# A change to a kernel

A Trainium2 kernel in raw Bass. Each change is traced through the code before it is run; then its result is given, and at the end why.

## The inputs

From the reference program:

~~~python
kernel_name = 'mk_sandwich_d1_jaxref_r8_e0248d'
_drawn_inputs = setup_inputs
def setup_inputs(seed: int=0):
    np.random.seed(seed)
    _w = jnp.asarray
    def _L0_attn_setup():
        import jax, jax.numpy as jnp
        import numpy as np
        B, T, C = (4, 512, 128)
        key = jax.random.key(seed)
        ks = jax.random.split(key, 6)
        s = 1.0 / np.sqrt(C)
        x = jax.random.normal(ks[0], (B, T, C), dtype=jnp.float32)
        Wi = jax.random.uniform(ks[1], (C, C), jnp.float32, -s, s)
        bi = jax.random.uniform(ks[2], (C,), jnp.float32, -s, s)
        Wr = jax.random.uniform(ks[3], (C, C), jnp.float32, -s, s)
        br = jax.random.uniform(ks[4], (C,), jnp.float32, -s, s)
        cap_lambda = jax.random.uniform(ks[5], (1,), jnp.float32, 0.9, 0.999)
        return {'x': x, 'Wi': Wi, 'bi': bi, 'Wr': Wr, 'br': br, 'cap_lambda': cap_lambda}
    _L0_attn_in = _L0_attn_setup()
    def _L0_ffn_setup():
        import jax, jax.numpy as jnp
        import numpy as np
        E = 32
        K = 4
        H = 128
        I = 96
        ROUTED_SCALING_FACTOR = 1.0
        key = jax.random.key(seed)
        k0, k1, k2, k3, k4, k5 = jax.random.split(key, 6)
        return {'hidden_states': jax.random.normal(k0, (1, 256, H), jnp.float32), 'gate_w': jax.random.normal(k1, (E, H), jnp.float32) * 0.02, 'w1': jax.random.normal(k2, (E, H, I), jnp.float32) * 0.02, 'w3': jax.random.normal(k3, (E, H, I), jnp.float32) * 0.02, 'w2': jax.random.normal(k4, (E, I, H), jnp.float32) * 0.02, 'e_bias': jax.random.normal(k5, (E,), jnp.float32) * 0.02}
    _L0_ffn_in = _L0_ffn_setup()
    _d = {'L0_attn_x': _L0_attn_in['x'], 'L0_attn_Wi': _L0_attn_in['Wi'], 'L0_attn_bi': _L0_attn_in['bi'], 'L0_attn_Wr': _L0_attn_in['Wr'], 'L0_attn_br': _L0_attn_in['br'], 'L0_attn_cap_lambda': _L0_attn_in['cap_lambda'], 'L0_ffn_gate_w': _L0_ffn_in['gate_w'], 'L0_ffn_w1': _L0_ffn_in['w1'], 'L0_ffn_w3': _L0_ffn_in['w3'], 'L0_ffn_w2': _L0_ffn_in['w2'], 'L0_ffn_e_bias': _L0_ffn_in['e_bias']}
    _x0 = _d['L0_attn_x']
    _d['L0_attn_x'] = jax.random.normal(jax.random.fold_in(jax.random.key(seed), 1), (16, 256, 128), dtype=_x0.dtype)
    del _x0
    return _d
def setup_inputs(seed=0):
    import zlib
    import numpy as np
    out = dict(_drawn_inputs(seed))
    spreads = {}
    factors = {'L0_attn_br': 4.451}
    for name, (base, spread) in spreads.items():
        noise = np.random.default_rng([zlib.crc32(name.encode()), seed]).standard_normal(out[name].shape)
        drawn = base * np.exp(spread * noise) if base else spread * noise
        out[name] = jnp.asarray(drawn.astype(out[name].dtype))
    for name, factor in factors.items():
        out[name] = (out[name] * factor).astype(out[name].dtype)
    return out
~~~

## The kernel

This version passes the check below. Parts that the changes do not touch are left out, as marked.

~~~python
from contextlib import ExitStack
import concourse.bass as bass
from concourse import mybir
ALU = mybir.AluOpType
ACT = mybir.ActivationFunctionType
AX_X = mybir.AxisListType.X
F32 = mybir.dt.float32
F16 = mybir.dt.float16
U32 = mybir.dt.uint32
I32 = mybir.dt.int32
P = 128
EPS = 1e-5
K = 4
GT = 4
HALVES = 2
SLOTS = 8
BODY = SLOTS // 2
ROUND = 2.0 ** 23
def sandwich_kernel(nc: bass.Bass, x, Wi, bi, Wr, br, cap, gate_w, w1, w3, w2, e_bias, out, xs, ys):
    B, T, C = x.shape
# ... lines 21 to 35 stand in the diff
        def sb(name, shape, dt=F32):
            return ctx.enter_context(nc.sbuf_tensor(name, shape, dt))
        def sem(name):
# ... lines 39 to 44 stand in the diff
        spread_at = [ps_tab[:, 3 * P:3 * P + EX], ps_pos[:, 3 * P + 72:3 * P + 72 + EX]]
        owner_at, moved_at = [ps_tab[0:1, P:2 * P], ps_tab[0:1, 2 * P:3 * P]], [ps_tab[0:1, 2 * P:3 * P], ps_tab[0:1, 3 * P:4 * P]]
        wi_raw, wr_raw, gate_raw = sb("wi_raw", [P, C]), sb("wr_raw", [P, C]), sb("gate_raw", [E, C])
        wiT, wrT, gateT = sb("wiT", [C, P]), sb("wrT", [C, P]), sb("gateT", [C, E])
        w13, w2s = sb("w13", [C, E, 2, I]), sb("w2s", [I, E, C])
        bias_i, bias_r, decay = sb("bias_i", [P, 1]), sb("bias_r", [P, 1]), sb("decay", [P, 6])
        ebias, ebias_half = sb("ebias", [P, E]), sb("ebias_half", [P, E])
        ident, zeros, eps_c = sb("ident", [P, P]), sb("zeros", [P, P]), sb("eps_c", [P, 1])
        before, ones = sb("before", [P, P], F16), sb("ones", [P, P], F16)
# ... lines 54 to 57 left out
        x_sb, xn2_all = sb("x_sb", [P, TILES, C]), sb("xn2_all", [P, TILES, C])
        row_xs, row_ys = sb("row_xs", [P, TILES, K], U32), sb("row_ys", [P, TILES, K], U32)
        val_all, top_rows = sb("val_all", [P, TILES, E]), sb("top_rows", [P, TILES, 8])
        th_all, wt_all = sb("th_all", [P, TILES, E]), sb("wt_all", [P, TILES, K])
        st1, mv1, std1 = sb("st1", [P, TILES, 6]), sb("mv1", [P, TILES, 2]), sb("std1", [P, TILES])
        rstd1, shift1 = sb("rstd1", [P, TILES]), sb("shift1", [P, TILES])
        LOTS = [(0, 1), (1, 2), (2, G)]
        xn, xnT = sb("xn", [P, GT, C]), sb("xnT", [C, GC])
        ti, tr, at, at2, bq = (sb(n, [P, GC]) for n in ("ti", "tr", "at", "at2", "bq"))
        gated, gx, hT = sb("gated", [P, GC]), sb("gx", [P, GC]), sb("hT", [P, GC])
        sth, mvh, stdh = sb("sth", [P, GT, 6]), sb("mvh", [P, GT, 2]), sb("stdh", [P, GT])
        rstdh, shifth, hn = sb("rstdh", [P, GT]), sb("shifth", [P, GT]), sb("hn", [P, GT, C])
        st2, mv2, std2 = sb("st2", [P, GT, 6]), sb("mv2", [P, GT, 2]), sb("std2", [P, GT])
        rstd2, xn2T = sb("rstd2", [P, GT]), sb("xn2T", [C, GC])
# ... lines 72 to 74 left out
        mask = sb("mask", [P, GT, E], F16)
# ... lines 76 to 80 left out
        unpack_all = [sb(f"unpack_all{h}", [P, E]) for h in range(HALVES)]
        expert_of = [sb(f"expert_of{h}", [1, P], I32) for h in range(HALVES)]
        row_of = [sb(f"row_of{h}", [1, P], I32) for h in range(HALVES)]
        steps_of = [sb(f"steps_of{h}", [1, 1], I32) for h in range(HALVES)]
# ... lines 85 to 99 stand in the diff
        s_wexp = sem("s_wexp")
        s_pad = [sem(f"s_pad{h}") for h in range(HALVES)]
        s_const, s_z0, s_setT, s_wT, a_bias, a_soft, v_decay, v_ebias = (sem(n) for n in (
            "s_const", "s_z0", "s_setT", "s_wT", "a_bias", "a_soft", "v_decay", "v_ebias"))
        v_st1, v_var1, a_std1, v_rstd1, v_shift1, a_xn, p_xn, pe_xnT, a_xnT = (sem(n) for n in (
            "v_st1", "v_var1", "a_std1", "v_rstd1", "v_shift1", "a_xn", "p_xn", "pe_xnT", "a_xnT"))
        pe_zi, pe_zr, a_ti, a_tr, a_at, a_at2, a_bq, v_gated, v_gx, v_scan, pe_h = (sem(n) for n in (
            "pe_zi", "pe_zr", "a_ti", "a_tr", "a_at", "a_at2", "a_bq", "v_gated", "v_gx", "v_scan", "pe_h"))
        v_sth, v_varh, a_stdh, v_rstdh, v_shifth, a_hn, v_x1 = (sem(n) for n in (
            "v_sth", "v_varh", "a_stdh", "v_rstdh", "v_shifth", "a_hn", "v_x1"))
        v_st2, v_var2, a_std2, v_rstd2, v_xn2, pe_x2T, a_x2T, pe_logit, a_th = (sem(n) for n in (
            "v_st2", "v_var2", "a_std2", "v_rstd2", "v_xn2", "pe_x2T", "a_x2T", "pe_logit", "a_th"))
        v_biased, v_top, v_left, v_mask, pe_pos, v_val, v_seen, v_rowf, v_row = (sem(n) for n in (
            "v_biased", "v_top", "v_left", "v_mask", "pe_pos", "v_val", "v_seen", "v_rowf", "v_row"))
        pe_cnt, v_nblk, pe_cum, v_owner, pe_tab, pe_own, v_tab, v_unpack = (sem(n) for n in (
            "pe_cnt", "v_nblk", "pe_cum", "v_owner", "pe_tab", "pe_own", "v_tab", "v_unpack"))
        v_quot, v_upto = sem("v_quot"), sem("v_upto")
        v_ysm, v_ysv, v_yst, v_ysrow = sem("v_ysm"), sem("v_ysv"), sem("v_yst"), sem("v_ysrow")
        v_weigh, v_wt = sem("v_weigh"), sem("v_wt")
        s_scat = [sem(f"s_scat{h}") for h in range(HALVES)]
        s_xb = [[sem(f"s_xb{h}_{u}") for u in range(SLOTS)] for h in range(HALVES)]
        s_ys = [[sem(f"s_ys{h}_{i}") for i in range(BODY)] for h in range(HALVES)]
# ... lines 122 to 130 stand in the diff
                eng.wait_ge(s, n)
        def wait_apart(eng, s, n):
            if not isinstance(n, int):
                eng.to_reg(n)
            eng.wait_ge(s_const, 2)
            eng.wait_ge(s, n)
        def real(g):
# ... lines 138 to 146 stand in the diff
                eng.load(regs, table[0:1, bass.ds(at, n)])
                return [eng.snap(r, min_val=0, max_val=top) for r in regs]
# ... lines 149 to 153 left out
        def _(sp):
            def load_x(g):
                sp.dma_start(x_sb[:, g * GT:(g + 1) * GT, :], x_rows[:, g * GT:(g + 1) * GT, :]).then_inc(s_x[g], 16)
            with nc.allow_non_contiguous_dma(reason="one bias per channel"):
                sp.dma_start(decay[:, 0:1], cap.rearrange("(a b) -> a b", a=1).to_broadcast([P, 1])).then_inc(s_cap, 16)
                load_x(0)
                sp.dma_start(wi_raw[:], Wi).then_inc(s_wi, 16)
                sp.dma_start(wr_raw[:], Wr).then_inc(s_wr, 16)
                sp.dma_start(bias_i[:], bi.rearrange("(p a) -> p a", a=1)).then_inc(s_small, 16)
                sp.dma_start(bias_r[:], br.rearrange("(p a) -> p a", a=1)).then_inc(s_small, 16)
                sp.dma_start(gate_raw[:], gate_w).then_inc(s_gate, 16)
                load_x(1)
                sp.dma_start(ebias[:], e_bias.rearrange("(a b) -> a b", a=1).to_broadcast([P, E])).then_inc(s_ebias, 16)
            for g in range(2, G):
                load_x(g)
            sp.wait_ge(s_const, 2)
            for h in range(HALVES):
                sp.dma_start(xs[h][0:E * REGION, :].rearrange("(e r) c -> r e c", r=REGION)[0:P, :, :],
# ... lines 172 to 186 stand in the diff
                    sp.dma_start(xb[:, u, :], xs[h][bass.ds(r, P), :]).then_inc(s_xb[h][u], 16)
                def step(q):
                    rows = eight(row_of[h], q * SLOTS + SLOTS, top)
                    for i in range(BODY):
                        sp.wait_ge(b_xT[h], q * BODY + i + 1)
                        for u in (2 * i, 2 * i + 1):
                            load(rows[u], u)
                rows = eight(row_of[h], 0, top)
                for u in range(SLOTS):
                    if h and u % 2 == 0:
                        wait_apart(sp, b_xT[h - 1], most_before * BODY + 2 * BODY + 1 + u // 2)
                    load(rows[u], u)
                with sp.Fori(0, most + 2) as q:
                    step(q)
                return most
# ... lines 202 to 209 stand in the diff
        def _(pool):
            pool.memset(eps_c[:], EPS)
# ... lines 212 to 220 left out
            pool.memset(zeros[:], 0.0).then_inc(s_const, 1)
# ... lines 222 to 236 left out
            pool.affine_select(out=tri[:], in_=tri[:], compare_op=ALU.is_ge, fill=0.0, base=0,
                               pattern=[[1, EX]], channel_multiplier=-1).then_inc(s_z0, 1)
            pool.wait_ge(s_z0, 8)
            pool.memset(in_total[E:EX, :], 0.0).then_inc(s_z0, 1)
            pool.wait_ge(s_z0, 9)
            pool.memset(round_up[E:EX, :], float((P - 1) * P)).then_inc(s_z0, 1)
            pool.wait_ge(s_z0, 10)
            pool.memset(expert_c[E:EX, :], float(E - 1)).then_inc(s_z0, 1)
            pool.wait_ge(s_z0, 11)
            pool.memset(region_c[E:EX, :], float(E * REGION + P + (P - 1) * P)).then_inc(s_z0, 1)
            pool.wait_ge(s_z0, 12)
            pool.tensor_copy(base[:], base_f[:]).then_inc(s_const, 1)
            for g in range(1, G - 1):
                pool.wait_ge(v_rstd1, min(g, 2) + 1)
# ... lines 251 to 258 stand in the diff
                        pool.indirect_dma_start(
                            out=xs[h], out_offset=bass.IndirectOffsetOnAxis(ap=row_xs[:, j, k:k + 1], axis=0),
                            in_=xn2_all[:, j, :], in_offset=None).then_inc(s_scat[h], 16)
            for h in range(HALVES):
                steps = steps_value(pool, h)
# ... lines 264 to 276 stand in the diff
                for j in range(GT):
                    ins = act.activation(out[:, j, :], source(j), ACT.Identity, bias=shift[:, j:j + 1], scale=rstd[:, j:j + 1])
                return ins
            def std_x(n):
                act.wait_ge(v_var1, LOTS[n][1])
                at = slice(LOTS[n][0] * GT, LOTS[n][1] * GT)
                act.activation(std1[:, at], mv1[:, at, 1], ACT.Sqrt, bias=eps_c[:]).then_inc(a_std1, 1)
            def std_h(g):
                act.wait_ge(v_varh, g + 1)
                act.activation(stdh[:], mvh[:, :, 1], ACT.Sqrt, bias=eps_c[:]).then_inc(a_stdh, 1)
            def gate_r(g):
                act.wait_ge(pe_zr, g + 1)
                act.activation(tr[:], ps_zr[:], ACT.Tanh, bias=bias_r[:], scale=0.5).then_inc(a_tr, 1)
# ... lines 290 to 313 left out
            def norm_x(g):
                act.wait_ge(v_shift1, min(g, 1) + 1)
                at = slice(g * GT, (g + 1) * GT)
# ... lines 317 to 382 left out
            most = [steps_value(act, 0)]
            act.preload_act_table(ACT.Silu)
            def slot(h, t, i, on):
# ... lines 386 to 390 left out
                if on[1]:
                    act.wait_ge(b_gu[h], t)
                    act.activation(silu[:, o, :, :], ps_gu[o][:, 0:4 * I].rearrange(
                        "t (b w i) -> t b w i", b=2, w=2)[:, :, 0, :], ACT.Silu).then_inc(b_silu[h], 1)
                if on[2]:
                    act.wait_ge(b_aT[h], t - 1)
                    act.copy(aT[:, p, :, :].rearrange("i b t -> i (b t)"), ps_aT[p][0:I, 0:2 * P]).then_inc(b_aTc[h], 1)
                if on[4]:
                    act.wait_ge(b_yc[h], t - 3)
                    act.dma_start(ys[h][bass.ds((t - 4) * (2 * P), 2 * P), :].rearrange("(b p) c -> p b c", p=P),
                                  yb[:, i, :, :]).then_inc(s_ys[h][i], 16)
# ... lines 402 to 441 stand in the diff
                for j in range(GT):
                    ins = dve.bn_stats(st[:, j, :], source(j))
                return ins
            def aggregate(st, mv):
                for j in range(GT):
                    ins = dve.bn_aggr(mv[:, j, :], st[:, j, :])
                return ins
            def shift(out, mv, r):
                return dve.scalar_tensor_tensor(out=out[:], in0=mv[:, :, 0], scalar=-1.0, in1=r[:], op0=ALU.mult, op1=ALU.mult)
            def best(e):
                dve.wait_ge(a_th, e + 1)
                dve.scalar_tensor_tensor(out=biased[:, :, 0:E], in0=th_all[:, e * GT:(e + 1) * GT, :], scalar=0.5,
                                         in1=ebias_half[:].unsqueeze(1).to_broadcast([P, GT, E]),
                                         op0=ALU.mult, op1=ALU.add).then_inc(v_biased, 1)
                dve.wait_ge(v_biased, e + 1)
                for j in range(GT):
                    ins = dve.max(top[:, j, 0, :], biased[:, j, 0:E])
                ins.then_inc(v_top, 1)
            def take_out(e):
                dve.wait_ge(v_top, e + 1)
                for j in range(GT):
                    ins = dve.match_replace(left[:, j, :], top[:, j, :, 0:K], biased[:, j, :], -3e38)
                ins.then_inc(v_left, 1)
            def chosen(e):
# ... lines 466 to 472 stand in the diff
                    dve.tensor_scalar(seen[eh][:, 0:E], rows_at[:, GT, :], 1.0 / P, None, ALU.mult).then_inc(v_seen, 1)
            def rows_cast(e):
                dve.wait_ge(v_val, e + 1)
                for j in range(e * GT, (e + 1) * GT):
                    ins = dve.max(top_rows[:, j, :], val_all[:, j, :])
                ins.then_inc(v_rowf, 1)
                dve.wait_ge(v_rowf, e + 1)
                dve.tensor_copy(row_xs[:, e * GT:(e + 1) * GT, :], top_rows[:, e * GT:(e + 1) * GT, 0:K]).then_inc(v_row, 1)
            def stats_x(g):
                dve.wait_ge(s_x[g], 16)
                bn(lambda j: tile(g * GT + j), st1[:, g * GT:(g + 1) * GT, :]).then_inc(v_st1, 1)
            def spread_x(g):
                dve.wait_ge(v_st1, g + 1)
                at = slice(g * GT, (g + 1) * GT)
                aggregate(st1[:, at, :], mv1[:, at, :]).then_inc(v_var1, 1)
            def inverse_x(n):
                at = slice(LOTS[n][0] * GT, LOTS[n][1] * GT)
                dve.wait_ge(a_std1, n + 1)
                dve.reciprocal(rstd1[:, at], std1[:, at]).then_inc(v_rstd1, 1)
            def shift_x(n):
                at = slice(LOTS[n][0] * GT, LOTS[n][1] * GT)
# ... lines 494 to 589 left out
            def tables(h, part):
                if part == 0:
                    dve.wait_ge(pe_cnt, h + 1)
                    dve.tensor_scalar(quot[:], small_at[h][0:EX, 0:1], round_up[:], 1.0 / P, ALU.add, ALU.mult).then_inc(v_quot, 1)
                    dve.tensor_tensor(cnt_row[:], small_at[h][0:EX, 0:1], region_c[:], ALU.add)
                    dve.wait_ge(v_quot, h + 1)
                    dve.tensor_scalar(nblk[:], quot[:], ROUND, -ROUND, ALU.add, ALU.add).then_inc(v_nblk, 1)
                if part == 1:
                    dve.wait_ge(pe_cum, h + 1)
                    dve.tensor_copy(upto[:], small_at[h][0:EX, 1:2])
                    dve.tensor_tensor(first[:], small_at[h][0:EX, 1:2], nblk[:], ALU.subtract)
                    dve.scalar_tensor_tensor(out=unpack[:], in0=small_at[h][0:EX, 1:2], scalar=-float(P), in1=cnt_row[:],
                                             op0=ALU.mult, op1=ALU.add)
                    dve.tensor_scalar(steps_f[:], small_at[h][0:1, 2:3], SLOTS / 2 - 0.5, 1.0 / SLOTS, ALU.add,
                                      ALU.mult).then_inc(v_upto, 1)
                    dve.wait_ge(v_upto, 2 * h + 1)
                    dve.tensor_scalar(below[:], block_no[:], upto[:], None, ALU.is_lt)
                    dve.tensor_scalar(spread[:], ident[0:EX, 0:EX], unpack[:], None, ALU.mult)
                    dve.tensor_scalar(steps_of[h][:], steps_f[:], ROUND, -ROUND - 3.0, ALU.add, ALU.add).then_inc(v_upto, 1)
                    dve.wait_ge(v_upto, 2 * h + 2)
                    dve.scalar_tensor_tensor(out=owner[:], in0=block_no[:], scalar=first[:], in1=below[:],
                                             op0=ALU.is_ge, op1=ALU.mult).then_inc(v_owner, 1)
                if part == 2:
                    dve.wait_ge(pe_own if h == 0 else pe_tab, h + 1)
                    dve.tensor_copy(unpack_all[h][:], spread_at[h][:, 0:E]).then_inc(v_unpack, 1)
                if part == 3 or h == 0 and part == 2:
                    dve.wait_ge(pe_own, h + 1)
# ... lines 617 to 639 stand in the diff
                    dve.wait_ge(v_row, g + 1)
                    dve.tensor_tensor(hot[:], val_all[:, tiles, :].unsqueeze(2).to_broadcast([P, GT, K, E]),
                                      top_rows[:, tiles, 0:K].unsqueeze(3).to_broadcast([P, GT, K, E]),
                                      ALU.is_equal).then_inc(v_weigh, 1)
                if part == 1:
                    dve.wait_ge(v_weigh, 6 * g + 1)
                    dve.tensor_tensor(picked[:], hot[:], th_all[:, tiles, :].unsqueeze(2).to_broadcast([P, GT, K, E]),
                                      ALU.mult).then_inc(v_weigh, 1)
                if part == 2:
                    dve.wait_ge(v_weigh, 6 * g + 2)
                    dve.tensor_reduce(wsel[:], picked[:], AX_X, ALU.add).then_inc(v_weigh, 1)
# ... lines 651 to 693 left out
            inverse_x(2)
            shift_x(2)
# ... lines 696 to 703 stand in the diff
                if on[1]:
                    dve.wait_ge(b_silu[h], t)
                    dve.tensor_tensor(act_a[:, o, :, :], silu[:, o, :, :], ps_gu[o][:, 0:4 * I].rearrange(
                        "t (b w i) -> t b w i", b=2, w=2)[:, :, 1, :], ALU.mult).then_inc(b_act[h], 1)
                if on[3]:
# ... lines 709 to 712 left out
                    dve.tensor_copy(yb[:, (i + 1) % BODY, :, :].rearrange("t b c -> t (b c)"),
                                    ps_y[o][:, 0:2 * P]).then_inc(b_yc[h], 1)
# ... lines 715 to 801 stand in the diff
            pe.wait_ge(s_wi, 16)
            pe.transpose(ps_tab[:, 0:P], wi_raw[:], ident[:])
            pe.wait_ge(s_wr, 16)
            pe.transpose(ps_tab[:, P:2 * P], wr_raw[:], ident[:])
# ... lines 806 to 815 stand in the diff
                for i in range(GT):
                    pe.matmul(rows[:, i + 1:GT + 1, :], ones[:], mask[:, i:i + 1, :].to_broadcast([P, GT - i, E]),
                              start=False, stop=False)
                pe.matmul(rows[:, 0:GT, :], ones[:], base[:].unsqueeze(1).to_broadcast([P, GT, E]), start=False, stop=False)
                ins = pe.matmul(rows[:, 0:GT, :], before[:], mask[:], start=False, stop=True)
                ins.then_inc(pe_pos, 1)
# ... lines 822 to 875 left out
            def second():
# ... lines 877 to 880 left out
                positions(0)
                gate_r(2)
# ... lines 883 to 889 stand in the diff
                    pe.matmul(small_at[h][0:EX, 1:2], tri[:], nblk[:], start=True, stop=True)
                    pe.matmul(small_at[h][0:1, 2:3], nblk[:], in_total[:], start=True, stop=True).then_inc(pe_cum, 1)
                if part == 2:
                    pe.wait_ge(v_owner, h + 1)
                    pe.matmul(spread_at[h], ones_ex[:], spread[:], start=True, stop=True).then_inc(pe_tab, 1)
                if part == 3 or h == 0 and part == 2:
                    ge(pe, v_unpack, 2 * h)
                    pe.matmul(owner_at[h], expert_c[:], owner[:], start=True, stop=True)
                    pe.matmul(moved_at[h], unpack[:], owner[:], start=True, stop=True).then_inc(pe_own, 1)
            step(-1)
            step(0)
# ... lines 901 to 911 stand in the diff
                    tables(1, 3)
            pe.wait_ge(a_ti, G)
            pe.wait_ge(a_tr, G)
            pe.wait_ge(a_hn, G)
            pe.wait_ge(a_th, G)
# ... lines 917 to 919 left out
            most = [steps_value(pe, 0)]
            def expert(i, b):
                return pe.snap(experts[i % BODY][b], min_val=0, max_val=E - 1)
            def slot(h, t, q, i, on):
# ... lines 924 to 944 left out
                if on[3]:
# ... lines 946 to 950 left out
                    for b in range(2):
                        ins = pe.matmul(ps_y[o][:, b * P:(b + 1) * P], aT[:, o, b, :],
                                        w2s[:, bass.ds(expert(i - 3, b), 1), :].rearrange("i a c -> i (a c)"),
                                        start=True, stop=True)
                    ins.then_inc(b_y[h], 1)
# ... lines 956 to 970 stand in the diff
    import numpy as _np
    import concourse.bacc as _bacc
# ... lines 973 to 986 left out
    for kind, rows in (("xs", (experts + 1) * (tokens + P)), ("ys", blocks * P)):
# ... lines 988 to 991 left out
~~~

## The check

Each version is built for the chip and then run in the instruction-level simulator with its race detector on. The run must end, and the outputs must be finite and agree with the reference within bounds. A version can fail by a data race, a semaphore race, a deadlock, NaN or inf, wrong values, a read of memory that it has not written, or a refusal by the build. The simulator fills memory that was never written with NaN and refuses most reads of bytes that still belong to an earlier tile.

## Change 1, to the kernel above

~~~diff
--- before.py
+++ after.py
@@ -21,15 +21,17 @@
     E, _, I = w1.shape
     TILES = B * T // P
     G = TILES // GT
-    GH = G // HALVES
-    TH = TILES // HALVES
+    GR = G - 1
+    FIRST = [0, GR // 2, GR]
+    T0 = [FIRST[h] * GT for h in range(HALVES)]
+    TH = [(FIRST[h + 1] - FIRST[h]) * GT for h in range(HALVES)]
     GC = GT * P
     SEQ = T
-    REGION = TH * P + P
+    REGION = TILES // HALVES * P + P
     MAX_BLOCKS = ys[0].shape[0] // P
-    FIXED = TH * K // 2 - BODY
+    FIXED = [n * K // 2 - BODY for n in TH]
     EX = E + 1
-    assert C == P and GC % SEQ == 0 and FIXED % BODY == 0 and EX <= P
+    assert C == P and GC % SEQ == 0 and all(n % BODY == 0 for n in FIXED) and EX <= P
     x_rows = x.rearrange("b t c -> (b t) c").rearrange("(n p) c -> p n c", p=P)
     out_rows = out.rearrange("b t c -> (b t) c").rearrange("(n p) c -> p n c", p=P)
     with ExitStack() as ctx:
@@ -39,6 +41,7 @@
             return ctx.enter_context(nc.semaphore(name))
         bank = [ctx.enter_context(nc.psum_tensor(f"bank{i}", [P, 512], F32)) for i in range(8)]
         ps_xnT, ps_zi, ps_zr, ps_h, ps_x2T, ps_logit, ps_pos, ps_tab = bank
+        ps_dg, ps_du, ps_dy = bank[0:2], bank[2:4], bank[4:6]
         ps_xbT, ps_gu, ps_aT, ps_y = (bank[2 * i:2 * i + 2] for i in range(4))
         rows_at = ps_pos[:, 2 * P:2 * P + (GT + 1) * E].rearrange("p (j e) -> p j e", e=E)
         small_at = [ps_tab[:, 0:3], ps_pos[:, 3 * P + 64:3 * P + 67]]
@@ -85,15 +88,19 @@
         xb = sb("xb", [P, SLOTS, C])
         xbT, yb = sb("xbT", [C, 2, 2, P]), sb("yb", [P, BODY, 2, C])
         silu, act_a, aT = sb("silu", [P, 2, 2, I]), sb("act_a", [P, 2, 2, I]), sb("aT", [I, 2, 2, P])
-        ys_shift, ys_top = sb("ys_shift", [P, TH, E]), sb("ys_top", [P, TH, 8])
+        ys_shift, ys_top = sb("ys_shift", [P, max(TH), E]), sb("ys_top", [P, max(TH), 8])
         hot, picked = sb("hot", [P, GT, K, E], F16), sb("picked", [P, GT, K, E])
         wsel, wscore = sb("wsel", [P, GT, K]), sb("wscore", [P, GT, K])
         wsum, winv = sb("wsum", [P, GT]), sb("winv", [P, GT])
-        yk = [sb(f"yk{h}", [P, TH, K, C]) for h in range(HALVES)]
-        mix = [sb("mix", [P, GT, C]), xn, hn]
+        yk = [sb(f"yk{h}", [P, TH[h], K, C]) for h in range(HALVES)]
+        gate_e, act_e = [ti, tr], [at, at2]
+        acc = gx[:].rearrange("p (j c) -> p j c", j=GT)
+        comb, share, dsum, dinv = sb("comb", [P, GT, E]), sb("share", [P, GT, E]), sb("dsum", [P, GT]), sb("dinv", [P, GT])
         xn_all = yk[1][:].rearrange("p j k c -> p (j k) c")
-        st3, mv3, std3, rstd3 = sb("st3", [P, GT, 6]), sb("mv3", [P, 2, GT, 2]), sb("std3", [P, 2, GT]), sb("rstd3", [P, 2, GT])
-        shift3 = sb("shift3", [P, 2, GT])
+        st3, mv3, std3 = sb("st3", [P, GT, 6]), sb("mv3", [P, TILES, 2]), sb("std3", [P, TILES])
+        rstd3, shift3 = sb("rstd3", [P, TILES]), sb("shift3", [P, TILES])
+        LAST = [(0, 3), (3, 5), (5, 6), (GR, G), (6, 7)]
+        ORDER = [0, 1, 2, 3, 4, 5, GR, 6]
         s_wi, s_wr, s_gate, s_small = sem("s_wi"), sem("s_wr"), sem("s_gate"), sem("s_small")
         s_cap, s_ebias = sem("s_cap"), sem("s_ebias")
         s_x = [sem(f"s_x{g}") for g in range(G)]
@@ -122,9 +129,10 @@
         b_xT, b_xc, b_gu, b_silu, b_act, b_aT, b_aTc, b_y, b_yc = (
             [sem(f"{n}{h}") for h in range(HALVES)] for n in (
                 "b_xT", "b_xc", "b_gu", "b_silu", "b_act", "b_aT", "b_aTc", "b_y", "b_yc"))
-        s_yk, s_last = [sem(f"s_yk{g}") for g in range(G - 1)], [sem(f"s_last{k}") for k in range(K)]
-        l_mix, a_first, c_ve, c_std, c_rstd, c_shift, a_last, c_fin = (sem(n) for n in (
-            "l_mix", "a_first", "c_ve", "c_std", "c_rstd", "c_shift", "a_last", "c_fin"))
+        s_yk = [sem(f"s_yk{g}") for g in range(GR)]
+        a_first, c_sum, c_ve, c_std, c_rstd, c_shift, a_last, c_fin = (sem(n) for n in (
+            "a_first", "c_sum", "c_ve", "c_std", "c_rstd", "c_shift", "a_last", "c_fin"))
+        d_gu, d_silu, d_act, d_y, d_acc, v_comb = (sem(n) for n in ("d_gu", "d_silu", "d_act", "d_y", "d_acc", "v_comb"))
         s_out = sem("s_out")
         def ge(eng, s, n):
             if not isinstance(n, int) or n > 0:
@@ -138,9 +146,14 @@
             return g is not None and 0 <= g < G
         def tile(t):
             return x_sb[:, t, :]
+        def half(g):
+            return int(g >= FIRST[1])
+        def gathered(g):
+            h = half(g)
+            return yk[h][:, g * GT - T0[h]:(g + 1) * GT - T0[h], :, :]
         def steps_value(eng, h):
             eng.wait_ge(v_tab, h + 1)
-            return eng.value_load(steps_of[h][0:1, 0:1], min_val=TH * K // SLOTS - 3, max_val=MAX_BLOCKS // SLOTS - 3)
+            return eng.value_load(steps_of[h][0:1, 0:1], min_val=TH[h] * K // SLOTS - 3, max_val=MAX_BLOCKS // SLOTS - 3)
         def rows_loader(eng, name, n):
             regs = [eng.alloc_register(f"{name}{i}") for i in range(n)]
             def load(table, at, top):
@@ -172,15 +185,15 @@
                              zeros[:].unsqueeze(1).to_broadcast([P, E, C])).then_inc(s_pad[h], 16)
                 sp.dma_start(xs[h][E * REGION + P:E * REGION + P + SLOTS * P, :].rearrange("(n p) c -> p n c", p=P),
                              zeros[:].unsqueeze(1).to_broadcast([P, SLOTS, C])).then_inc(s_pad[h], 16)
-                sp.dma_start(ys[h].rearrange("(n p) c -> p n c", p=P)[:, TH * K:, :],
-                             zeros[:].unsqueeze(1).to_broadcast([P, MAX_BLOCKS - TH * K, C])).then_inc(s_pad[h], 16)
+                sp.dma_start(ys[h].rearrange("(n p) c -> p n c", p=P)[:, TH[h] * K:, :],
+                             zeros[:].unsqueeze(1).to_broadcast([P, MAX_BLOCKS - TH[h] * K, C])).then_inc(s_pad[h], 16)
             sp.dma_start(w13[:, :, 0, :], w1.rearrange("e h i -> h e i")).then_inc(s_wexp, 16)
             sp.dma_start(w13[:, :, 1, :], w3.rearrange("e h i -> h e i")).then_inc(s_wexp, 16)
             sp.dma_start(w2s[:], w2.rearrange("e i h -> i e h")).then_inc(s_wexp, 16)
             eight = rows_loader(sp, "row", SLOTS)
             def blocks(h, most_before):
                 sp.wait_ge(s_pad[h], 48)
-                sp.wait_ge(s_scat[h], 16 * TH * K)
+                sp.wait_ge(s_scat[h], 16 * TH[h] * K)
                 most = steps_value(sp, h)
                 top = (E + 1) * REGION - P
                 def load(r, u):
@@ -202,8 +215,8 @@
             most_before = None
             for h in range(HALVES):
                 most_before = blocks(h, most_before)
-            for g in range(G):
-                sp.wait_ge(c_fin, g + 1)
+            for n, g in enumerate(ORDER):
+                sp.wait_ge(c_fin, n + 1)
                 sp.dma_start(out_rows[:, g * GT:(g + 1) * GT, :], x_sb[:, g * GT:(g + 1) * GT, :]).then_inc(s_out, 16)
             sp.wait_ge(s_out, 16 * G)
         @block.gpsimd
@@ -251,8 +264,8 @@
                 for t in range(g * GT, (g + 1) * GT):
                     ins = pool.tensor_scalar(xn_all[:, t, :], tile(t), mv1[:, t, 0:1], rstd1[:, t:t + 1], ALU.subtract, ALU.mult)
                 ins.then_inc(p_xn, 1)
-            for g in range(G):
-                h = g // GH
+            for g in range(GR):
+                h = half(g)
                 pool.wait_ge(v_row, g + 1)
                 for j in range(g * GT, g * GT + GT):
                     for k in range(K):
@@ -264,13 +277,13 @@
                 for i in range(BODY):
                     wait_apart(pool, s_ys[h][i], steps * 16 + 48)
                 pool.wait_ge(v_ysrow, h + 1)
-                for g in range(h * GH, h * GH + GH):
+                for g in range(FIRST[h], FIRST[h + 1]):
                     for k in range(K):
                         for j in range(g * GT, g * GT + GT):
                             pool.indirect_dma_start(
-                                out=yk[h][:, j - h * TH, k, :], out_offset=None, in_=ys[h],
+                                out=yk[h][:, j - T0[h], k, :], out_offset=None, in_=ys[h],
                                 in_offset=bass.IndirectOffsetOnAxis(ap=row_ys[:, j, k:k + 1], axis=0),
-                            ).then_inc(s_last[k] if g == G - 1 else s_yk[g], 16)
+                            ).then_inc(s_yk[g], 16)
         @block.scalar
         def _(act):
             def norm(out, source, rstd, shift):
@@ -402,40 +415,57 @@
             for h in range(HALVES):
                 if h:
                     most.append(steps_value(act, 1))
-                for t in range(FIXED):
+                for t in range(FIXED[h]):
                     slot(h, t, t % BODY, stages(t))
-                with act.Fori(FIXED // BODY - 1, most[h] + 2) as q:
+                with act.Fori(FIXED[h] // BODY - 1, most[h] + 2) as q:
                     for i in range(BODY):
                         slot(h, q * BODY + BODY + i, i, stages())
                 for t in range(4):
                     slot(h, most[h] * BODY + 3 * BODY + t, t, stages(left=t))
-            def first_choice(g):
-                h, b = int(g >= GH), g % 3
+            def weighted(g, j):
                 act.wait_ge(v_wt, g + 1)
-                if g >= 3:
-                    act.wait_ge(c_fin, g - 2)
-                if g == G - 1:
-                    act.wait_ge(s_last[0], 16 * GT)
-                else:
-                    act.wait_ge(s_yk[g], 16 * GT * K)
+                act.wait_ge(s_yk[g], 16 * GT * K)
+                for k in range(K):
+                    row = gathered(g)[:, j, k, :]
+                    ins = act.activation(row, row, ACT.Identity, scale=wt_all[:, g * GT + j, k:k + 1])
+                if j == GT - 1:
+                    ins.then_inc(a_first, 1)
+            def root_last(n):
+                at = slice(LAST[n][0] * GT, LAST[n][1] * GT)
+                act.wait_ge(c_ve, [3, 5, 6, 7, 8][n])
+                act.activation(std3[:, at], mv3[:, at, 1], ACT.Sqrt, bias=eps_c[:]).then_inc(c_std, 1)
+            def norm_last(g, n):
+                act.wait_ge(c_shift, n + 1)
                 for j in range(GT):
                     t = g * GT + j
-                    ins = act.activation(mix[b][:, j, :], yk[h][:, t - h * TH, 0, :], ACT.Identity, scale=wt_all[:, t, 0:1])
-                ins.then_inc(a_first, 1)
-            def norm_last(g):
-                b = g % 3
-                act.wait_ge(c_shift, g + 1)
-                for j in range(GT):
-                    ins = act.activation(mix[b][:, j, :], mix[b][:, j, :], ACT.Identity,
-                                         bias=shift3[:, g % 2, j:j + 1], scale=rstd3[:, g % 2, j:j + 1])
+                    ins = act.activation(gathered(g)[:, j, 0, :], gathered(g)[:, j, 0, :], ACT.Identity,
+                                         bias=shift3[:, t:t + 1], scale=rstd3[:, t:t + 1])
                 ins.then_inc(a_last, 1)
-            for g in range(G):
-                first_choice(g)
-                if g:
-                    norm_last(g - 1)
-                act.wait_ge(c_ve, g + 1)
-                act.activation(std3[:, g % 2, :], mv3[:, g % 2, :, 1], ACT.Sqrt, bias=eps_c[:]).then_inc(c_std, 1)
-            norm_last(G - 1)
+            def between(e):
+                if e < 16:
+                    weighted(e // 4, e % 4)
+                elif e == 16:
+                    root_last(0)
+                elif e < 20:
+                    norm_last(e - 17, 0)
+                elif e < 28:
+                    weighted(e // 4 - 1, e % 4)
+                elif e == 28:
+                    root_last(1)
+                elif e < 31:
+                    norm_last(e - 26, 1)
+            for e in range(E):
+                act.wait_ge(d_gu, e + 1)
+                ge(act, d_act, e - 1)
+                act.activation(gate_e[e % 2][0:I, :], ps_dg[e % 2][0:I, :], ACT.Silu).then_inc(d_silu, 1)
+                between(e)
+            for j in range(GT):
+                weighted(6, j)
+            root_last(2)
+            root_last(3)
+            norm_last(5, 2)
+            root_last(4)
+            norm_last(6, 4)
         @block.vector
         def _(dve):
             def bn(source, st):
@@ -466,7 +496,7 @@
                 dve.wait_ge(v_left, e + 1)
                 dve.tensor_tensor(mask[:], left[:, :, 0:E], biased[:, :, 0:E], ALU.not_equal).then_inc(v_mask, 1)
             def rows(e):
-                eh = int(e >= GH)
+                eh = half(e)
                 dve.wait_ge(pe_pos, e + 1)
                 dve.tensor_tensor(val_all[:, e * GT:(e + 1) * GT, :], rows_at[:, 0:GT, :], mask[:], ALU.mult).then_inc(v_val, 1)
                 with nc.allow_low_precision(reason="128ths of counts up to 2048 are exact"):
@@ -617,23 +647,24 @@
                     dve.tensor_copy(expert_of[h][:], owner_at[h])
                     dve.tensor_tensor(row_of[h][:], moved_at[h], block_row[:], ALU.add).then_inc(v_tab, 1)
             def packed_rows(h, part):
-                tiles = slice(h * TH, (h + 1) * TH)
+                n = TH[h]
+                tiles = slice(T0[h], T0[h] + n)
                 if part == 0:
                     dve.wait_ge(v_unpack, h + 1)
-                    dve.scalar_tensor_tensor(out=ys_shift[:], in0=val_all[:, tiles, :], scalar=0.0,
-                                             in1=unpack_all[h][:].unsqueeze(1).to_broadcast([P, TH, E]),
+                    dve.scalar_tensor_tensor(out=ys_shift[:, 0:n, :], in0=val_all[:, tiles, :], scalar=0.0,
+                                             in1=unpack_all[h][:].unsqueeze(1).to_broadcast([P, n, E]),
                                              op0=ALU.is_gt, op1=ALU.mult).then_inc(v_ysm, 1)
                 if part == 1:
                     dve.wait_ge(v_ysm, h + 1)
-                    dve.tensor_tensor(ys_shift[:], val_all[:, tiles, :], ys_shift[:], ALU.subtract).then_inc(v_ysv, 1)
-                if part in (2, 3, 4, 5):
+                    dve.tensor_tensor(ys_shift[:, 0:n, :], val_all[:, tiles, :], ys_shift[:, 0:n, :], ALU.subtract).then_inc(v_ysv, 1)
+                if part in (2, 3, 4, 5) and (part - 2) * GT < n:
                     dve.wait_ge(v_ysv, h + 1)
                     for j in range((part - 2) * GT, (part - 1) * GT):
                         ins = dve.max(ys_top[:, j, :], ys_shift[:, j, :])
                     ins.then_inc(v_yst, 1)
                 if part == 6:
-                    dve.wait_ge(v_yst, 4 * h + 4)
-                    dve.tensor_copy(row_ys[:, tiles, :], ys_top[:, :, 0:K]).then_inc(v_ysrow, 1)
+                    dve.wait_ge(v_yst, FIRST[h + 1])
+                    dve.tensor_copy(row_ys[:, tiles, :], ys_top[:, 0:n, 0:K]).then_inc(v_ysrow, 1)
             def weigh(g, part):
                 tiles = slice(g * GT, (g + 1) * GT)
                 if part == 0:
@@ -696,8 +727,8 @@
             second()
             for s in range(2, G + 1):
                 step(s)
-                if GH + 2 <= s < GH + 5:
-                    tables(0, s - GH - 2)
+                if FIRST[1] + 2 <= s < FIRST[1] + 5:
+                    tables(0, s - FIRST[1] - 2)
             most = [steps_value(dve, 0)]
             def slot(h, t, stored, i, on):
                 o = 1 - i % 2
@@ -715,87 +746,139 @@
             def weights(n):
                 for part in ((n % 4,) if n % 4 < 3 else range(3, 7)):
                     weigh(n // 4, part)
+            def shares(part):
+                if part == 0:
+                    dve.tensor_scalar(share[:], th_all[:, GR * GT:, :], 0.5, 0.5, ALU.mult, ALU.add).then_inc(v_comb, 1)
+                if part == 1:
+                    dve.wait_ge(v_comb, 1)
+                    dve.wait_ge(v_mask, G)
+                    dve.tensor_tensor(comb[:], share[:], mask[:], ALU.mult).then_inc(v_comb, 1)
+                    dve.wait_ge(v_comb, 2)
+                    dve.tensor_reduce(dsum[:], comb[:], AX_X, ALU.add).then_inc(v_comb, 1)
+                if part == 2:
+                    dve.wait_ge(v_comb, 3)
+                    dve.reciprocal(dinv[:], dsum[:]).then_inc(v_comb, 1)
+                    dve.wait_ge(v_comb, 4)
+                    dve.tensor_tensor(share[:], comb[:], dinv[:].unsqueeze(2).to_broadcast([P, GT, E]),
+                                      ALU.mult).then_inc(v_comb, 1)
             def ahead(t):
-                if t == 3:
-                    rows(G - 1)
                 if t in (5, 7, 9):
                     tables(1, (t - 5) // 2)
                 if t == 10:
                     tables(1, 3)
             def aside(h, t):
                 if h:
-                    if t < 6:
-                        packed_rows(1, t + 1)
-                    elif t < 4 * G - 9:
-                        weights(t + 9)
+                    if t < 7:
+                        packed_rows(1, t)
+                    else:
+                        weights(t)
                 elif t == 0:
-                    best(G - 1)
+                    best(GR)
                 elif t == 1:
-                    take_out(G - 1)
-                    chosen(G - 1)
+                    take_out(GR)
+                    chosen(GR)
                 elif t == 2:
                     packed_rows(0, 0)
                 elif t == 3:
-                    rows_cast(G - 1)
+                    shares(0)
                 elif t < 10:
                     packed_rows(0, t - 3)
-                elif t == 12:
-                    packed_rows(1, 0)
-                elif t > 12:
+                elif t < 13:
+                    if t > 10:
+                        shares(t - 10)
+                else:
                     weights(t - 13)
             for h in range(HALVES):
                 if h:
                     most.append(steps_value(dve, 1))
-                for t in range(FIXED):
+                for t in range(FIXED[h]):
                     if h and 3 <= t < 3 + BODY:
                         wait_apart(dve, s_ys[0][t - 3], most[0] * 16 + 48)
                     slot(h, t, max(0, (t - 7) // BODY + 1), t % BODY, stages(t))
                     aside(h, t)
-                with dve.Fori(FIXED // BODY - 1, most[h] + 2) as q:
+                with dve.Fori(FIXED[h] // BODY - 1, most[h] + 2) as q:
                     for i in range(BODY):
                         slot(h, q * BODY + BODY + i, q + (i + 1) // BODY, i, stages())
                 for t in range(3):
                     slot(h, most[h] * BODY + 3 * BODY + t, most[h] + 2, t, stages(left=t))
-            def inverse(g):
-                dve.wait_ge(c_std, g + 1)
-                dve.reciprocal(rstd3[:, g % 2, :], std3[:, g % 2, :]).then_inc(c_rstd, 1)
-            def shift_last(g):
-                dve.wait_ge(c_rstd, g + 1)
-                dve.scalar_tensor_tensor(out=shift3[:, g % 2, :], in0=mv3[:, g % 2, :, 0], scalar=-1.0,
-                                         in1=rstd3[:, g % 2, :], op0=ALU.mult, op1=ALU.mult).then_inc(c_shift, 1)
+            def sums(g, n):
+                rows = gathered(g)
+                if n == 0:
+                    dve.wait_ge(a_first, g + 1)
+                    dve.scalar_tensor_tensor(out=rows[:, :, 0:2, :], in0=rows[:, :, 0:2, :], scalar=1.0, in1=rows[:, :, 2:4, :],
+                                             op0=ALU.mult, op1=ALU.add).then_inc(c_sum, 1)
+                if n == 1:
+                    dve.wait_ge(c_sum, 3 * g + 1)
+                    dve.scalar_tensor_tensor(out=rows[:, :, 0, :], in0=rows[:, :, 0, :], scalar=1.0, in1=rows[:, :, 1, :],
+                                             op0=ALU.mult, op1=ALU.add).then_inc(c_sum, 1)
+                if n == 2:
+                    dve.wait_ge(c_sum, 3 * g + 2)
+                    bn(lambda j: rows[:, j, 0, :], st3).then_inc(c_sum, 1)
+                if n == 3:
+                    dve.wait_ge(c_sum, 3 * g + 3)
+                    aggregate(st3, mv3[:, g * GT:(g + 1) * GT, :]).then_inc(c_ve, 1)
+            def inverse_last(n):
+                at = slice(LAST[n][0] * GT, LAST[n][1] * GT)
+                dve.wait_ge(c_std, n + 1)
+                dve.reciprocal(rstd3[:, at], std3[:, at]).then_inc(c_rstd, 1)
+                dve.wait_ge(c_rstd, n + 1)
+                shift(shift3[:, at], mv3[:, at, :], rstd3[:, at]).then_inc(c_shift, 1)
             def add_last(g):
                 dve.wait_ge(a_last, g + 1)
-                dve.tensor_tensor(x_sb[:, g * GT:(g + 1) * GT, :], mix[g % 3][:], x_sb[:, g * GT:(g + 1) * GT, :],
+                dve.tensor_tensor(x_sb[:, g * GT:(g + 1) * GT, :], gathered(g)[:, :, 0, :], x_sb[:, g * GT:(g + 1) * GT, :],
                                   ALU.add).then_inc(c_fin, 1)
-            def combine(g, h):
-                b = g % 3
-                dve.wait_ge(a_first, g + 1)
-                for k in range(1, K):
-                    if g == G - 1:
-                        dve.wait_ge(s_last[k], 16 * GT)
-                    if k > 1:
-                        dve.wait_ge(l_mix, g * K + k - 1)
-                    for j in range(GT):
-                        t = g * GT + j
-                        ins = dve.scalar_tensor_tensor(out=mix[b][:, j, :], in0=yk[h][:, t - h * TH, k, :],
-                                                       scalar=wt_all[:, t, k:k + 1], in1=mix[b][:, j, :],
+            def between(e):
+                if 4 <= e < 20:
+                    sums(e // 4 - 1, e % 4)
+                if 24 <= e:
+                    sums(e // 4 - 2, e % 4)
+                if e == 17:
+                    inverse_last(0)
+                if 19 <= e < 22:
+                    add_last(e - 19)
+                if e == 29:
+                    inverse_last(1)
+                if e >= 30:
+                    add_last(e - 27)
+            def gather_in(e):
+                dve.wait_ge(d_y, e + 1)
+                ge(dve, d_acc, e)
+                for j in range(GT):
+                    y = ps_dy[e % 2][:, j * C:(j + 1) * C]
+                    if e == 0:
+                        ins = dve.tensor_scalar(acc[:, j, :], y, share[:, j, e:e + 1], None, ALU.mult)
+                    else:
+                        ins = dve.scalar_tensor_tensor(out=acc[:, j, :], in0=y, scalar=share[:, j, e:e + 1], in1=acc[:, j, :],
                                                        op0=ALU.mult, op1=ALU.add)
-                    ins.then_inc(l_mix, 1)
-                    if k == 1 and g:
-                        inverse(g - 1)
-                    if k == 2 and g:
-                        shift_last(g - 1)
-                dve.wait_ge(l_mix, g * K + K - 1)
-                bn(lambda j: mix[b][:, j, :], st3).then_inc(l_mix, 1)
-                if g:
-                    add_last(g - 1)
-                dve.wait_ge(l_mix, g * K + K)
-                aggregate(st3, mv3[:, g % 2, :, :]).then_inc(c_ve, 1)
-            for g in range(G):
-                combine(g, int(g >= GH))
-            inverse(G - 1)
-            shift_last(G - 1)
-            add_last(G - 1)
+                ins.then_inc(d_acc, 1)
+            dve.wait_ge(v_comb, 5)
+            for e in range(E):
+                dve.wait_ge(d_silu, e + 1)
+                ge(dve, d_y, e - 1)
+                dve.tensor_tensor(act_e[e % 2][0:I, :], gate_e[e % 2][0:I, :], ps_du[e % 2][0:I, :], ALU.mult).then_inc(d_act, 1)
+                if e:
+                    gather_in(e - 1)
+                between(e)
+            gather_in(E - 1)
+            dve.wait_ge(d_acc, E)
+            bn(lambda j: acc[:, j, :], st3).then_inc(d_acc, 1)
+            dve.wait_ge(d_acc, E + 1)
+            aggregate(st3, mv3[:, GR * GT:, :]).then_inc(c_ve, 1)
+            sums(6, 0)
+            sums(6, 1)
+            inverse_last(2)
+            sums(6, 2)
+            sums(6, 3)
+            inverse_last(3)
+            add_last(5)
+            for j in range(GT):
+                t = GR * GT + j
+                ins = dve.tensor_scalar(acc[:, j, :], acc[:, j, :], mv3[:, t, 0:1], rstd3[:, t:t + 1], ALU.subtract, ALU.mult)
+            ins.then_inc(d_acc, 1)
+            dve.wait_ge(d_acc, E + 2)
+            dve.tensor_tensor(x_sb[:, GR * GT:, :], acc, x_sb[:, GR * GT:, :], ALU.add).then_inc(c_fin, 1)
+            inverse_last(4)
+            add_last(6)
         @block.tensor
         def _(pe):
             pe.wait_ge(s_const, 2)
@@ -806,10 +889,10 @@
             pe.wait_ge(s_gate, 16)
             pe.transpose(ps_tab[:, 2 * P:2 * P + E], gate_raw[:], ident[0:E, 0:E]).then_inc(s_setT, 1)
             def positions(g):
-                h = g // GH
+                h = half(g)
                 pe.wait_ge(v_mask, g + 1)
                 ge(pe, v_val, g)
-                if g % GH:
+                if g not in FIRST:
                     pe.wait_ge(v_seen, g)
                 rows = rows_at
                 pe.matmul(rows, ones[:], seen[h][:, 0:E].unsqueeze(1).to_broadcast([P, GT + 1, E]), start=True, stop=False)
@@ -883,7 +966,7 @@
                 turn_h(1)
             def tables(h, part):
                 if part == 0:
-                    pe.wait_ge(v_seen, (h + 1) * GH)
+                    pe.wait_ge(v_seen, FIRST[h + 1])
                     pe.matmul(small_at[h][0:EX, 0:1], seen[h][:], ones[:, 0:1], start=True, stop=True).then_inc(pe_cnt, 1)
                 if part == 1:
                     pe.wait_ge(v_nblk, h + 1)
@@ -901,11 +984,9 @@
             second()
             for s in range(2, G + 1):
                 step(s)
-                if GH + 1 <= s < GH + 4:
-                    tables(0, s - GH - 1)
+                if FIRST[1] + 1 <= s < FIRST[1] + 4:
+                    tables(0, s - FIRST[1] - 1)
             def ahead(t):
-                if t == 3:
-                    positions(G - 1)
                 if t in (5, 7, 9):
                     tables(1, (t - 5) // 2)
                 if t == 10:
@@ -956,15 +1037,27 @@
             for h in range(HALVES):
                 if h:
                     most.append(steps_value(pe, 1))
-                for t in range(FIXED):
+                for t in range(FIXED[h]):
                     if h and t == 3:
                         wait_apart(pe, b_yc[0], most[0] * BODY + 3 * BODY)
                     slot(h, t, t // BODY, t % BODY, stages(t))
-                with pe.Fori(FIXED // BODY - 1, most[h] + 2) as q:
+                with pe.Fori(FIXED[h] // BODY - 1, most[h] + 2) as q:
                     for i in range(BODY):
                         slot(h, q * BODY + BODY + i, q + 1, i, stages())
                 for t in range(BODY):
                     slot(h, most[h] * BODY + 3 * BODY + t, most[h] + 3, t, stages(left=t))
+            for e in range(E + 1):
+                if e < E:
+                    ge(pe, d_act, e - 1)
+                    pe.matmul(ps_dg[e % 2][0:I, :], w13[:, e, 0, :], xn2T[:], start=True, stop=True)
+                    pe.matmul(ps_du[e % 2][0:I, :], w13[:, e, 1, :], xn2T[:], start=True, stop=True).then_inc(d_gu, 1)
+                if e:
+                    pe.wait_ge(d_act, e)
+                    ge(pe, d_acc, e - 2)
+                    for j in range(GT):
+                        ins = pe.matmul(ps_dy[(e - 1) % 2][:, j * C:(j + 1) * C], act_e[(e - 1) % 2][0:I, j * P:(j + 1) * P],
+                                        w2s[:, e - 1, :], start=True, stop=True)
+                    ins.then_inc(d_y, 1)
 _INS = ["L0_attn_x", "L0_attn_Wi", "L0_attn_bi", "L0_attn_Wr", "L0_attn_br", "L0_attn_cap_lambda",
         "L0_ffn_gate_w", "L0_ffn_w1", "L0_ffn_w3", "L0_ffn_w2", "L0_ffn_e_bias"]
 def kernel(**inputs):
~~~

### Trace

1. Hunks in order.
- Constants: `GR`=7, `FIRST`=[0,3,7], `T0`=[0,12], `TH`=[12,16], `FIXED`=[20,28]; `REGION` stays 16·128+128=2176.
- PSUM aliases: `ps_dg` banks 0-1, `ps_du` banks 2-3, `ps_dy` banks 4-5.
- Buffers: `yk[0]` shrinks and `mix` goes. `gate_e`=ti/tr, `act_e`=at/at2 and `acc`=gx alias old ones; `comb`, `share`, `dsum`, `dinv` are new; `mv3/std3/rstd3/shift3` are per tile.
- Semaphores: `c_sum`, `d_*`, `v_comb` added; `s_last`, `l_mix` removed.
- Halves: `steps_value`, zero pads, scatter counts and gathers use the new bounds; output goes in `ORDER`.
- ACT, DVE and PE: a new combine, and group 7 computed densely over 32 experts. `positions(7)`, `rows(7)`, `rows_cast(7)` removed; `tables(0,·)` one step earlier.

2. Space. `yk[0]` loses 4·4·128·4 = 8192 bytes per partition and `mix` 2048. The additions are two 512-byte tiles, two of 16 bytes and a few hundred bytes of statistics. The total falls.

3. Block loops. For half 0 the fewest blocks are 12·4=48; `steps_f` gives (48+3.5)/8=6.44, rounded to 6, minus 3 = 3. `min_val` = 48//8-3 = 3, which agrees. `FIXED[0]`=20 covers t=0..19, then `Fori(4, 5)` at least runs t=20..23: 24 pairs, 48 blocks. The tails start at 3·4+12=24. Each `s_ys[0][i]` gets most+3 stores, matching `most*16+48`. Half 1 gives min 5, 28 slots, `Fori(6, ≥7)`. Both close.

4. Scatter counts. Pool runs g=0..6 with `half(g)`: 3·16=48 DMAs on `s_scat[0]` and 64 on `s_scat[1]`; SP waits 16·48 and 16·64. Gathers run over `range(FIRST[h], FIRST[h+1])`, index `j - T0[h]` 0..11 and 0..15, 16 DMAs per `s_yk[g]`, waited in full at 256. The Trainium skill's DMA page says only the full count proves all data landed when DMAs share a semaphore; the wait takes the full count.

5. Do all aside parts still run? Half 0: t=4..9 gives `packed_rows(0, 1..6)`. Part 5 is skipped because 12<12 is false, so `v_yst` is 3 = `FIRST[1]`. Half 1 adds four, giving 7 = `FIRST[2]`. `weights(t-13)` for t=13..19 gives n=0..6, and `weights(t)` for t=7..27 gives n=7..27. That is 28 values, four per group for groups 0..6, with no gap.

6. Does removal of `positions(7)` take away an ordering for bank 6? It waited on `v_val` 7 before the block phase used `ps_y[0]`. A `ps_y` write needs aT, which needs `b_act` from DVE, and the `b_act` instruction follows `rows(6)` on the DVE queue. `tables(1,0)` waits `v_seen` `FIRST[2]`=7 itself. `positions(3)` starts the new half: `if g not in FIRST` skips the wait and `seen[1]` is untouched until `rows(3)`, which waits `pe_pos` 4. `tables(0,·)` keeps its distance from the group it needs (before: s=5 with v_seen 4; now s=4 with v_seen 3). The bodies of `step` are left out, so only this offset is established.

7. Router weights of group 7. `chosen(7)` at t=1 writes `mask`. The last PE reader of `mask` is `positions(6)`, whose `pe_pos` 7 `rows(6)` awaited. `shares(0)` at t=3 follows `best(7)`, which waited `a_th` 8. `shares(1)` and `(2)` run at t=11 and 12: `v_comb` 1, then 2, 3, then 4, 5, each RAW waited. `share` is rewritten only after wait 4, so `comb`'s read of it is finished. The formula 0.5·th+0.5, masked and divided by its sum, is sigmoid weighting.

8. Dense start: can PE write banks 0..5 while the block phase still reads them? PE's last `ps_y` matmul consumes the last aT copy, so `b_aTc` is final. That copy follows the final `b_act`, which follows the last silu read of `ps_gu`, and gu needed the last xbT copy. Bank 0-5 readers are therefore finished. The waits sit in left-out lines, but the chain is the data dependence. `xn2T` last holds group 7, and `w13` was awaited for the blocks. Operands: lhsT [128,96], rhs [128,512], output [96,512], exactly one bank.

9. Dense ring, e=0, 1, 2, 31.
- PE e=0: gu(0). e=1: gu(1) in banks 1 and 3, then `d_act` 1, dy(0) in bank 4.
- PE e=2: waits `d_act` 1 before reusing banks 0 and 2. DVE's act(0) followed `d_silu` 1, so both readers are done. dy(2) at PE e=3 waits `d_acc` 1 before bank 4 is reused.
- DVE e: `ge(d_y, e-1)` protects `act_e[e%2]` from dy(e-2). ACT `ge(d_act, e-1)` protects `gate_e`.
- `gather_in(e-1)` waits `d_y` e, posted in PE iteration e, which needs `d_act` e and `d_acc` e-2, both already posted. No cycle; e=31 and the trailing PE iteration 32 follow the same form.
- The four dy matmuls use disjoint columns, each with `start=True, stop=True`. The PSUM page says a start clears bits, not data, and nothing accumulates here.

10. Old contents of ti, tr, at, at2, gx. Their last readers belong to group 7's attention, upstream of `a_hn` and `a_th`; DVE and PE both passed later events. `acc` is written whole at e=0 by `tensor_scalar`.

11. Can the interleaved combine deadlock? `a_first` 1 comes from ACT e=3, awaited by DVE e=4. `c_ve` 3 comes from DVE e=15, awaited by ACT e=16. DVE e=17 waits `c_std` 1 (ACT e=16). ACT e=17 issues its silu before `norm_last(0,0)`, so DVE e=17 can reach `c_shift` 1. `add_last(0..2)` run at e=19..21 after `a_last` 1..3. `sums(4)` at 24..27 needs `a_first` 5 from ACT e=23; `c_ve` 5 at 27 feeds ACT 28, then DVE 29, then ACT 29 and 30, then `add_last(3)` and `(4)` at 30 and 31. All closed.

12. Tail. `sums(5,3)` makes `c_ve` 6, the acc aggregate 7, `sums(6,3)` 8; `root_last` waits [3,5,6,7,8] for LAST (0,3),(3,5),(5,6),(7,8),(6,7), which match. ACT order is root 2, root 3, norm 5, root 4, norm 6. DVE order is inverse 2, inverse 3, `add_last(5)`, group 7, inverse 4, `add_last(6)`. No wait points backwards. `c_fin` order is 0..5, 7, 6, equal to `ORDER`. `d_acc` reaches 32, 33, 34, matching waits E, E+1, E+2.

13. Same-engine RAW. The Vector page warns that DRAIN does not make a read-after-write safe. `c_sum` waits 3g+1, +2, +3 separate the sums, bn and aggregate. `mv3` is read by `shift` after `c_std`, which followed `c_ve`; `rstd3` is read after `c_rstd`. `norm_last` overwrites choice 0 only after `c_shift`, which follows the statistics.

14. Weighing. No fault was found. The riskiest new accesses are PE's reuse of banks 0-5, closed by the final aT dependence, and `ps_dy`, closed by `ge(pe, d_acc, e - 2)`. What remains is the left-out `step` code around the earlier `tables(0,·)`. The forecast is a pass.

Verdict before the run: it passes the check (chance of passing: 86 in 100).

### Result

The version passed the check. It also gave the right result on a Trainium2 chip.

## Why change 1 passed

A near version failed with a data race:

~~~text
RaceCondition: Single-core race (core 0)
READ(yk1) without proper synchronization with prior op WRITE(yk1) which is DVE instruction #927, but this READ is only synchronized with DVE instructions through #922.
Prior Instruction I-4041 : DVE TensorScalarPtr wait:S[a_first]>=7 out=[dt.float32@yk1_set+6144:[[8192, 128], [512, 4], [1, 256]]] in=[dt.float32@yk1_set+6144:[[8192, 128], [512, 4], [1, 256]], 1, dt.float32@yk1_set+6400:[[8192, 128], [512, 4], [1, 256]]] op0=AluOpType.mult reverse0=False op1=AluOpType.add reverse1=False apply_transpose=False is_tensor_scalar_addr=False is_scalar_tensor_tensor=True is_tensor_tensor_scan=False negate_second_output=False  update:S[c_sum]++1
[cut]
~~~

From that version to this one:

~~~diff
--- before.py
+++ after.py
@@ -862,6 +862,6 @@
             gather_in(E - 1)
             dve.wait_ge(d_acc, E)
-            bn(lambda j: acc[:, j, :], st3).then_inc(c_sum, 3)
-            dve.wait_ge(c_sum, 3 * GR - 3 + 3)
+            bn(lambda j: acc[:, j, :], st3).then_inc(d_acc, 1)
+            dve.wait_ge(d_acc, E + 1)
             aggregate(st3, mv3[:, GR * GT:, :]).then_inc(c_ve, 1)
             sums(6, 0)
@@ -876,5 +876,5 @@
                 ins = dve.tensor_scalar(acc[:, j, :], acc[:, j, :], mv3[:, t, 0:1], rstd3[:, t:t + 1], ALU.subtract, ALU.mult)
             ins.then_inc(d_acc, 1)
-            dve.wait_ge(d_acc, E + 1)
+            dve.wait_ge(d_acc, E + 2)
             dve.tensor_tensor(x_sb[:, GR * GT:, :], acc, x_sb[:, GR * GT:, :], ALU.add).then_inc(c_fin, 1)
             inverse_last(4)
~~~

The easiest place to break is the count on `c_sum`, which orders the in-place sums of one group. `sums(0..5, ·)` each raise it by 3, so it is 18 when the tail starts. `sums(6, 0)` makes it 19, `sums(6, 1)` waits `3 * g + 1` = 19, and the next waits are 20 and 21. This stays exact because the statistics of `acc` post to the other semaphore: `bn(lambda j: acc[:, j, :], st3).then_inc(d_acc, 1)`, followed by a wait for `E + 1` = 33 after 32 increments from `gather_in`.

The near version posted `then_inc(c_sum, 3)` there. `c_sum` was then 21 before `sums(6, 0)`, so the wait for 19 was already met. The message names the write waiting on `a_first` >= 7 at offset 6144 of `yk1`, which is tile 24 - 12 = 12 times 512: `sums(6, 0)`. The reader is not named; likely `sums(6, 1)`. "Through #922" fits the last `bn_stats` of `acc`, since four `bn_aggr` stand between it and #927.

The deciding rule, from the Vector skill page and enforced in the message, is that queue order does not make a same-engine read-after-write safe. A wait does so only if earlier increments cannot meet it.

The trace in hindsight. The forecast was right. Steps 12 and 13 decided it: the `d_acc` values 32, 33, 34 and the `c_sum` waits 3g+1, +2, +3 recount correctly. Step 13 lists those waits without adding the increments up to 18 before `sums(6, 0)`, the very count that the near version broke. Steps 6, 8 and 10 rested partly on left-out lines: the place of `rows(6)`, the waits of the block slots, the last contents of `xn2T`, and the last readers of the reused buffers. The pass in the simulator and the right result on the chip settle the doubt about the earlier `tables(0, ·)` for these inputs.

To carry over. When a change lets a second producer post to a semaphore whose waits are computed per group, add up every increment before each wait and check that the wait cannot be met before its own producer completes, also between two Vector instructions.
